# A change to a kernel

A Trainium2 kernel in raw Bass. Each change is traced through the code before it is run; then its result is given, and at the end why.

## The inputs

From the reference program:

~~~python
kernel_name = 'mk_flamingo_gated_d1_seqx_r8_376c1c'
~~~

The reference program's inputs, by name, type and shape:

~~~text
x: float32 [4, 256, 256]
ctx_512: float32 [4, 256, 64]
g_xattn: float32 [1]
g_ffn: float32 [1]
L0_xattn_Wq: float32 [2048, 256]
L0_xattn_w_kc_q: float32 [16, 128, 192]
L0_xattn_w_kc_kv: float32 [16, 128, 64]
L0_xattn_W_qr: float32 [16, 192, 64]
L0_xattn_W_kr: float32 [16, 64, 64]
L0_xattn_Wo: float32 [256, 2048]
L0_ffn_in_gamma: float32 [256]
L0_ffn_in_beta: float32 [256]
L0_ffn_agg_w: float32 [256, 256]
L0_ffn_agg_b: float32 [256]
L0_ffn_pn_gamma: float32 [256]
L0_ffn_pn_beta: float32 [256]
L0_ffn_d1_w: float32 [256, 1024]
L0_ffn_d1_b: float32 [1024]
L0_ffn_d2_w: float32 [1024, 256]
L0_ffn_d2_b: float32 [256]
L0_ffn_bc_w: float32 [256, 256]
L0_ffn_bc_b: float32 [256]
L0_ffn_gate_w: float32 [256, 256]
L0_ffn_gate_b: float32 [256]
L0_ffn_out_gamma: float32 [256]
L0_ffn_out_beta: float32 [256]
~~~

## The kernel

This version passes the check below. Parts that the changes do not touch are left out, as marked.

~~~python
from contextlib import ExitStack
import concourse.bass as bass
from concourse import mybir
F32 = mybir.dt.float32
F32R = mybir.dt.float32r
BF16 = mybir.dt.bfloat16
ALU = mybir.AluOpType
ACT = mybir.ActivationFunctionType
AX = mybir.AxisListType
P = 128
NB, S, D = 4, 256, 256
H, K, DC, DCQ, R = 16, 128, 64, 192, 64
HID = 1024
STEPS = 4
NU = NB * S // P
KB = D // P
LB = S // P
HG = 4
NG = H // HG
JQ = DCQ // 2
HB = HID // P
EPS_BLOCK, EPS_FFN = 1e-5, 1e-6
PROBS_BUFS = 5
OUT_BUFS = 3
Y_BUFS = 2
W_CHUNKS = 8
PARTS = 3
QB = P // NB
SLAB = (1, 0, 2, 3)
WIDE = 66
SLOTS = {
    "load_ident": (6,),
    "load_wkcq": (8, 9, 10, 12, 20, 35, 46, 47),
    "load_wqr": (1, 25, 32, 48),
    "load_wkr": (19,),
    "load_wq": (28, 36, 56, 62),
    "load_x": (13, 51),
    "load_x_rest": (71,),
    "load_rope": (4,),
    "load_ctx": (2,),
    "load_wo": (49, 69),
    "load_wkckv": (68,),
    "load_g": (84,),
    "kv_dup": (43, 66),
    "load_small": (80,),
    "load_vec": (52,),
    "load_ffn": (137,),
    "wkrT": (16, 18),
    "kv_rope": (0,),
    "g_tanh": (97,),
    "kvT": (23, 24),
    "vecT": (118,),
    "wkcqT": (3, 5, 11, 17, 22, 33, 38, 39),
    "qrT": (7, 27, 40, 42),
    "qk": (26, 31, 45, 54),
    "foldAT": (29, 41, 61, 63),
    "foldA": (34, 44, 67, 73),
    "woT": (59, 60, 70, 74, 82, 86, 91, 93),
    "foldB": (79, 81, 99, 100),
    "x_stats": (14, 15, 50, 53, 90, 98, 171, 185),
    "x_norm": (21, 30, 57, 65, 95, 109, 189, 229),
    "xT": (37, 87, 144, 239),
    "gq": (55, 58, 76, 78, 94, 104, 110, 113, 151, 161, 173, 179, 246, 263, 264, 295),
    "smax": (64, 72, 75, 77, 83, 85, 88, 89, 102, 106, 108, 112, 116, 119, 125, 127, 130, 132, 138, 140, 146, 150,
        152, 159, 162, 167, 170, 178, 188, 198, 199, 208, 209, 211, 214, 222, 228, 235, 241, 245, 258, 261, 269,
        270, 275, 281, 282, 287, 288, 292, 294, 304, 308, 314, 316, 324, 328, 330, 345, 350, 352, 356, 358, 359),
    "q_hi_load": (92, 121, 135, 183, 238, 283, 323, 343),
    "shiftT": (96, 133, 163, 216, 249, 300, 333, 364),
    "st": (105, 107, 111, 114, 115, 124, 126, 129, 143, 145, 147, 149, 153, 156, 168, 169, 174, 176, 180, 190,
# ... lines 70 to 88 left out
    "downT": (225, 255, 284, 306),
    "bc": (313,),
    "bc_rows": (337, 338, 340),
    "f_pre": (341, 368, 370, 381, 391, 402, 411, 413),
    "f_norm": (349, 378, 382, 394, 395, 406, 414, 415),
}
def mixed(u):
    return u < NU // 2
def x_tile(u):
    return SLAB[u] if mixed(u) else u
def first_row(u):
    if not mixed(u):
        return 0
    return S - 2 * QB * (1 + u // 2) + QB * (SLAB[u] % 2)
def kv_batch(u, g):
    return g if mixed(u) else u - NU // 2
def smax_order(u):
    return (0, 2, 4, 6, 1, 3, 5, 7) if mixed(u) else (0, 2, 1, 3, 4, 6, 5, 7)
def steps():
    units, pairs, groups, halves = range(NU), range(NU // 2), range(NG), range(2)
    thought = range(STEPS + 1)
    return {
        "load_ident": [()], "load_wkcq": [(g, i) for g in groups for i in halves], "load_wqr": [(g,) for g in groups],
        "load_wkr": [()], "load_wq": [(g,) for g in groups], "load_x": [(U,) for U in halves], "load_x_rest": [()],
        "load_rope": [()], "load_ctx": [()], "load_wo": [(i,) for i in halves], "load_wkckv": [()], "load_g": [()],
        "kv_dup": [(i,) for i in halves], "load_small": [()], "load_vec": [()], "load_ffn": [()],
        "wkrT": [(i,) for i in halves], "kv_rope": [()], "g_tanh": [()], "kvT": [(i,) for i in halves], "vecT": [(0,)],
        "wkcqT": [(g, i) for g in groups for i in halves], "qrT": [(g,) for g in groups], "qk": [(g,) for g in groups],
        "foldAT": [(g,) for g in groups], "foldA": [(g,) for g in groups], "woT": [(i,) for i in range(2 * NG)],
        "foldB": [(g,) for g in groups], "x_stats": [(u,) for u in units], "x_norm": [(u,) for u in units],
        "xT": [(U,) for U in pairs], "gq": [(U, g) for U in pairs for g in groups],
        "smax": [(u, j) for u in units for j in smax_order(u)], "q_hi_load": [(u,) for u in units],
        "shiftT": [(u,) for u in units], "st": [(u, g, lb) for u in units for g in groups for lb in range(LB)],
        "pv": [(u, g) for u in units for g in groups], "ctxT": [(u, i) for u in units for i in halves],
        "out": [(u,) for u in units], "out_rest": [(u,) for u in units], "y_stats": [(u,) for u in units], "y_norm": [(u,) for u in units],
        "yT": [(u,) for u in units], "gate": [(u,) for u in units],
        "w_parts": [(i, c) for i in halves for c in range(W_CHUNKS)],
        "c_stats": [(k,) for k in thought], "c_norm": [(k,) for k in thought],
        "thoughtT": [(k,) for k in range(STEPS + 2)], "agg": [(0,)], "up": [(k,) for k in range(STEPS)],
        "down": [(k,) for k in range(STEPS)], "downT": [(k,) for k in range(STEPS)], "bc": [(0,)],
        "bc_rows": [(i,) for i in range(3)], "f_pre": [(u,) for u in units], "f_norm": [(u,) for u in units],
    }
def make_plan():
    at = [(slot, (name,) + of) for name, all_of in steps().items() for slot, of in zip(SLOTS[name], all_of)]
    return [entry for _, entry in sorted(at)]
RINGS = {
    "max_ring": ("wkrT", "qk", "foldAT", "smax"),
    "score_ring": ("wkcqT", "woT", "st"),
    "ctx_ring": ("qrT", "foldB", "pv"),
    "misc_ring": ("kvT", "xT", "vecT", "foldA", "gq", "shiftT", "ctxT", "out", "yT", "gate", "thoughtT", "agg",
                  "up", "down", "downT", "bc", "bc_rows"),
}
SPLIT = ("kvT", "xT", "foldA", "foldB", "gq", "ctxT")
STATS = ("x_stats", "y_stats", "c_stats", "f_pre")
def gated_cross_attention_ffn(nc, t, out):
# ... lines 144 to 148 left out
    def nth(stages):
        return {e: n + 1 for n, e in enumerate(e for e in plan if e[0] in stages)}
    split_n = nth(SPLIT)
    stats_n = nth(STATS)
    x_norm_n, y_norm_n, c_norm_n = nth(("x_norm",)), nth(("y_norm",)), nth(("c_norm",))
# ... lines 154 to 156 left out
    with ExitStack() as ctx:
        def sb(name, shape, dt=F32, stack=ctx):
            return stack.enter_context(nc.sbuf_tensor(name, shape, dt))
        def sem(name):
            return ctx.enter_context(nc.semaphore(name))
        ps = ctx.enter_context(nc.psum_tensor("ps", [P, 8, 512], F32))
# ... lines 163 to 166 left out
        kv1 = sb("kv1", [P, NB, LB, DC + 1])
        kv_hi2 = sb("kv_hi2", [P, NB, S], F32R)
        kv_lo = sb("kv_lo", [P, NB, S], F32R)
        x = sb("x", [P, NU, D])
# ... lines 171 to 175 left out
        A_lo = sb("A_lo", [P, KB, H * DC], F32R)
        B_hi = sb("B_hi", [P, H // 2, D], F32R)
        B_lo = sb("B_lo", [P, H // 2, D], F32R)
        agg_w = sb("agg_w", [P, KB, D])
# ... lines 180 to 226 left out
        AT = sb("AT", [P, 2, HG // 2, D], F32, stage)
# ... lines 228 to 237 left out
        gt = sb("gt", [P, NU, D])
        row_pick = sb("row_pick", [NB, NB + 1, P])
        split_stage = ExitStack()
        w_rest = sb("w_rest", [P, KB * HID], F32, split_stage)
        split_stage.close()
        bc_all = sb("bc_all", [P, NB + 1, D])
        fin = sb("fin", [P, OUT_BUFS, D])
        fin_in = sb("fin_in", [P, 2, D])
        d1_parts = sb("d1_parts", [P, PARTS, KB, HID], BF16)
        d2_parts = sb("d2_parts", [P, PARTS, HB, D], BF16)
        full = [sem(f"full{i}") for i in range(8)]
        free = [sem(f"free{i}") for i in range(8)]
        hi_done = sem("hi_done")
        ident_in, rope_in, ctx_in, row_pick_in = sem("ident_in"), sem("rope_in"), sem("ctx_in"), sem("row_pick_in")
        x_in = [sem(f"x_in{i}") for i in range(3)]
        wkr_in = sem("wkr_in")
        wqr_in = [sem(f"wqr_in{g}") for g in range(NG)]
        wkcq_in = [sem(f"wkcq_in{i}") for i in range(2 * NG)]
        wq_in = [sem(f"wq_in{g}") for g in range(NG)]
        wo_in = [sem(f"wo_in{i}") for i in range(2)]
        wkckv_in = sem("wkckv_in")
        vec_in, g_in, small_in = sem("vec_in"), sem("g_in"), sem("small_in")
        gate_w_in, agg_w_in, bc_w_in = sem("gate_w_in"), sem("agg_w_in"), sem("bc_w_in")
        d1_in, d2_in = sem("d1_in"), sem("d2_in")
        w_parts_made = sem("w_parts_made")
        kv_dup_in = sem("kv_dup_in")
        thought_parts_made, hid_parts_made = sem("thought_parts_made"), sem("hid_parts_made")
        q_hi_in = [sem(f"q_hi_in{i}") for i in range(2)]
        shift_in = [sem(f"shift_in{i}") for i in range(2)]
        last_in = sem("last_in")
        stored = [sem(f"stored{i}") for i in range(OUT_BUFS)]
        kv_made = sem("kv_made")
        ones_row = sem("ones_row")
        qrT_odd_copied = sem("qrT_odd_copied")
        q_hi_cleared = sem("q_hi_cleared")
        small_cleared = sem("small_cleared")
        g_tanh_made = sem("g_tanh_made")
        out_scaled = sem("out_scaled")
        stats_made = sem("stats_made")
        rstd_made = sem("rstd_made")
        x_normed, y_normed, c_normed = sem("x_normed"), sem("y_normed"), sem("c_normed")
        gated = sem("gated")
        hid_in_made = sem("hid_in_made")
        gelu_made = sem("gelu_made")
        beta_added = sem("beta_added")
        fin_made = sem("fin_made")
        dve_chain, pool_chain = sem("dve_chain"), sem("pool_chain")
        def bank(e):
            return ps[:, place[e], :]
        def claim(pe, e):
            if turn[e]:
                pe.wait_ge(free[place[e]], turn[e])
        def filled(eng, e):
            eng.wait_ge(full[place[e]], turn[e] + 1)
        def taken(eng, e):
            eng.wait_ge(free[place[e]], turn[e] + 1)
        def q_part(U, j, odd, rows):
            n = 2 * NB if mixed(2 * U) else 2
            view = q_split[U % 2][rows, :].rearrange("p (n a two k i q) -> p a two k i n q", n=n, a=2, two=2, k=2, i=2)
            return view[:, j // 2, odd, j % 2]
        def q_from(e, rows):
            n = 2 * NB if mixed(2 * e[1]) else 2
            return bank(e)[rows, :].rearrange("p (i n q) -> p i n q", i=2, n=n)
        def q_rows(u, odd, rows):
            n = NB if mixed(u) else 1
            cols = q_split[u // 2 % 2][rows, u % 2 * H * P:(u % 2 + 1) * H * P]
            return cols.rearrange("p (n two q) -> p n two q", n=2 * n, two=2)[:, :, odd, :]
        def ctx_cols(tile, e):
            _, u, half = e
            if not mixed(u):
                return tile[:, 4 * half:4 * half + 4, :].rearrange("p g q -> p (g q)")
            pair = tile[:, :, 2 * QB * half:2 * QB * (half + 1)]
            return pair.rearrange("p g (b q) -> p b g q", b=2)
        def ctx_from(e):
            if not mixed(e[1]):
                return bank(e)
            return bank(e).rearrange("p (b g q) -> p b g q", b=2, g=H // 2)
        def qrT_cols(g, odd):
            return qrT[:, g % 2, :].rearrange("p (i two k) -> p i two k", two=2, k=P)[:, :, odd, :]
        lower, upper = slice(0, 64), slice(64, 128)
        block = ctx.enter_context(nc.Block())
        @block.sync
        def _(sp):
            def load_slabs(U):
                rows = slice(S - 2 * QB * (U + 1), S - 2 * QB * U)
                src = t["x"][:, rows, :].rearrange("b (s q) d -> b q s d", s=2)
                for b in range(NB):
                    sp.dma_start(x[QB * b:QB * (b + 1), 2 * U:2 * U + 2, :], src[b]).then_inc(x_in[U], 16)
            for e in plan:
# ... lines 327 to 329 left out
                if name == "load_wkcq":
                    _, g, i = e
                    two = slice(HG * g + 2 * i, HG * g + 2 * i + 2)
                    sp.dma_start(wkcq[:, two, :], t["L0_xattn_w_kc_q"].rearrange("h k q -> k h q")[:, two, :]
                                 ).then_inc(wkcq_in[2 * g + i], 16)
                if name == "load_wqr":
                    hs = slice(HG * e[1], HG * (e[1] + 1))
                    sp.dma_start(wqr[:, hs, :, :].rearrange("p h j r -> p h (j r)"),
                                 t["L0_xattn_W_qr"].rearrange("h (p j) r -> p h (j r)", j=2)[:, hs, :]
                                 ).then_inc(wqr_in[e[1]], 16)
                if name == "load_wkr":
                    sp.dma_start(wkr[:, :, :], t["L0_xattn_W_kr"].rearrange("(g two) d r -> (two d) g r", two=2)
                                 ).then_inc(wkr_in, 16)
                if name == "load_wq":
                    hs = slice(HG * e[1], HG * (e[1] + 1))
                    sp.dma_start(wq[:, hs, :], t["L0_xattn_Wq"].rearrange("(h k) m -> k h m", k=K)[:, hs, :]
                                 ).then_inc(wq_in[e[1]], 16)
                if name == "load_x":
                    load_slabs(e[1])
                if name == "load_x_rest":
                    sp.dma_start(x[:, NB:NU, :], t["x"][:, 0:P, :].rearrange("b p d -> p b d")).then_inc(x_in[2], 16)
                if name == "load_rope":
                    sp.dma_start(consts[:, P:], t["consts"][:, P:]).then_inc(rope_in, 16)
                if name == "load_ctx":
                    sp.dma_start(ctxt[:, :, :, :], t["ctx_512"].rearrange("b (l p) d -> p b l d", p=P)
                                 ).then_inc(ctx_in, 16)
                if name == "load_wo":
                    cols = slice(e[1] * H * K // 2, (e[1] + 1) * H * K // 2)
                    sp.dma_start(wo[:, :, cols], t["L0_xattn_Wo"].rearrange("(b p) n -> p b n", p=P)[:, :, cols]
                                 ).then_inc(wo_in[e[1]], 16)
                if name == "load_wkckv":
                    sp.dma_start(wkckv[:, :, :], t["L0_xattn_w_kc_kv"].rearrange("h k d -> k h d")
                                 ).then_inc(wkckv_in, 16)
                if name == "load_g":
                    sp.dma_start(g_raw[:, 0:1], t["g_xattn"].partition_broadcast(P)).then_inc(g_in, 16)
                    sp.dma_start(g_raw[:, 1:2], t["g_ffn"].partition_broadcast(P)).then_inc(g_in, 16)
                if name == "kv_dup":
                    i = e[1]
                    sp.wait_ge(hi_done, split_n[("kvT", i)])
                    sp.dma_start(kv_hi2[64:128, 2 * i:2 * i + 2, :].bitcast(F32),
                                 kv_hi2[0:64, 2 * i:2 * i + 2, :].bitcast(F32)).then_inc(kv_dup_in, 16)
                if name == "load_small":
                    sp.dma_start(out_gamma[:, :], t["L0_ffn_out_gamma"].partition_broadcast(P)).then_inc(small_in, 16)
                    sp.dma_start(out_beta[:, :], t["L0_ffn_out_beta"].partition_broadcast(P)).then_inc(small_in, 16)
                    sp.dma_start(gate_b[:, :], t["L0_ffn_gate_b"].partition_broadcast(P)).then_inc(small_in, 16)
                    sp.dma_start(agg_b[:, :], t["L0_ffn_agg_b"].partition_broadcast(NB)).then_inc(small_in, 16)
                    sp.dma_start(d2_b[:, :], t["L0_ffn_d2_b"].partition_broadcast(NB)).then_inc(small_in, 16)
                    sp.dma_start(bc_b[:, :], t["L0_ffn_bc_b"].partition_broadcast(NB)).then_inc(small_in, 16)
                if name == "load_vec":
                    sp.wait_ge(small_cleared, 1)
                    for i, vec in enumerate(("in_gamma", "in_beta", "pn_gamma", "pn_beta")):
                        sp.dma_start(vec_rows[2 * i:2 * i + 2, :], t["L0_ffn_" + vec].rearrange("(b p) -> b p", p=P)
                                     ).then_inc(vec_in, 16)
                    sp.dma_start(vec_rows[8:16, :], t["L0_ffn_d1_b"].rearrange("(b p) -> b p", p=P)
                                 ).then_inc(vec_in, 16)
                if name == "load_ffn":
                    sp.dma_start(gate_w[:, :, :], t["L0_ffn_gate_w"].rearrange("(b p) n -> p b n", p=P)
                                 ).then_inc(gate_w_in, 16)
                    sp.dma_start(agg_w[:, :, :], t["L0_ffn_agg_w"].rearrange("(b p) n -> p b n", p=P)
                                 ).then_inc(agg_w_in, 16)
                    sp.dma_start(bc_w[:, :, :], t["L0_ffn_bc_w"].rearrange("(b p) n -> p b n", p=P)
                                 ).then_inc(bc_w_in, 16)
                if e == ("st", 0, 0, 0):
                    filled(sp, ("foldA", NG - 1))
                    filled(sp, ("foldB", NG - 1))
                    sp.dma_start(w_rest[:, :].rearrange("p (b n) -> p b n", b=KB),
# ... lines 396 to 401 left out
                if e[0] == "q_hi_load":
                    u = e[1]
                    sp.wait_ge(hi_done, split_n[("gq", u // 2, NG - 1)])
                    if u >= 2:
                        filled(sp, ("st", u - 2, NG - 1, 1))
                    for odd in range(2):
                        src = q_rows(u, odd, slice(64 * odd, 64 * odd + 64))
                        dst = q_hi[0:64, u % 2, :].rearrange("p (n two q) -> p n two q", two=2, n=src.shape[1])
                        sp.dma_start(dst[:, :, odd, :].bitcast(F32), src.bitcast(F32)).then_inc(q_hi_in[u % 2], 16)
# ... lines 411 to 421 left out
                if e[0] == "f_norm":
                    u, n = e[1], f_norm_n[e]
                    sp.wait_ge(fin_made, n)
                    rows = slice(first_row(u), first_row(u) + (QB if mixed(u) else P))
                    dst = out[:, rows, :] if mixed(u) else out[kv_batch(u, 0), rows, :]
                    sp.dma_start(dst, fin[:, (n - 1) % OUT_BUFS, :]).then_inc(stored[(n - 1) % OUT_BUFS], 16)
# ... lines 428 to 430 left out
        def _(pool):
            chained = [0]
            def link(ins):
                chained[0] += 1
                ins.then_inc(pool_chain, 1)
                pool.wait_ge(pool_chain, chained[0])
            link(pool.memset(minus_half[:, :], -0.5))
            link(pool.memset(row_max[:, :, :], 0.0))
            link(pool.memset(thoughtT[:, :, :], 0.0))
            link(pool.memset(down_sumT[:, :, :], 0.0))
            link(pool.memset(thought[:, :], 0.0))
            link(pool.memset(thought_norm[:, :], 0.0))
            pool.memset(vec_rows[:, :], 0.0).then_inc(small_cleared, 1)
            link(pool.memset(kv1[:, :, :, DC:DC + 1], 1.0))
            pool.memset(q_hi[64:P, :, :].bitcast(F32), 0.0).then_inc(q_hi_cleared, 1)
            pool.wait_ge(q_hi_cleared, 1)
            for e in plan:
                if e[0] == "kv_rope":
                    pool.wait_ge(rope_in, 16)
                    pool.wait_ge(ctx_in, 16)
                    half = DC // 2
                    for b in range(NB):
                        kv = kv1[:, b, :, 0:DC]
                        pool.tensor_tensor(kv, ctxt[:, b], rope_cos, ALU.mult)
                        pool.tensor_tensor(rope_t[:, :, 0:half], ctxt[:, b, :, half:DC], rope_sin[:, :, 0:half],
                                           ALU.mult)
                        link(pool.tensor_tensor(rope_t[:, :, half:DC], ctxt[:, b, :, 0:half],
                                                rope_sin[:, :, half:DC], ALU.mult))
                        pool.tensor_tensor(kv, kv, rope_t[:, :, :], ALU.add).then_inc(kv_made, 1)
                        pool.wait_ge(kv_made, b + 1)
                if e[0] in STATS:
                    n = job[e]
                    rows = NB if e[0] == "c_stats" else P
                    eps = EPS_FFN if e[0] in ("c_stats", "f_pre") else EPS_BLOCK
                    pool.wait_ge(stats_made, stats_n[e])
                    link(pool.tensor_scalar(var_eps[0:rows, n:n + 1], mean_var[0:rows, n, 1:2], eps, None, ALU.add))
                    pool.tensor_tensor(rstd[0:rows, n:n + 1], var_eps[0:rows, n:n + 1], minus_half[0:rows, :],
                                       ALU.pow).then_inc(rstd_made, 1)
                if e[0] == "w_parts":
                    _, i, c = e
                    pool.wait_ge(d2_in if i else d1_in, 16)
                    cols = slice(c * KB * HID // W_CHUNKS, (c + 1) * KB * HID // W_CHUNKS)
                    parts = (d2_parts if i else d1_parts)[:, :, :, :].rearrange("p i b n -> p i (b n)")[:, :, cols]
                    link(pool.tensor_copy(parts[:, 0, :], w_rest[:, cols]))
                    link(pool.tensor_tensor(w_rest[:, cols], w_rest[:, cols], parts[:, 0, :], ALU.subtract))
                    link(pool.tensor_copy(parts[:, 1, :], w_rest[:, cols]))
                    pool.tensor_tensor(parts[:, 2, :], w_rest[:, cols], parts[:, 1, :], ALU.subtract
                                       ).then_inc(w_parts_made, 1)
                if e == ("out", 0):
                    pool.wait_ge(g_tanh_made, 1)
                    pool.wait_ge(small_in, 16 * 6)
                    pool.tensor_scalar(out_gamma[:, :], out_gamma[:, :], g_tanh[:, 1:2], None, ALU.mult
                                       ).then_inc(out_scaled, 1)
                    link(pool.tensor_scalar(out_beta[:, :], out_beta[:, :], g_tanh[:, 1:2], None, ALU.mult))
                if e[0] == "f_pre":
                    xu = x[:, x_tile(e[1]), :]
                    pool.tensor_tensor(xu, xu, out_beta[:, :], ALU.add).then_inc(beta_added, 1)
        @block.scalar
        def _(act):
            for e in plan:
                name = e[0]
                if name == "g_tanh":
                    act.wait_ge(g_in, 32)
                    act.activation(g_tanh[:, :], g_raw[:, :], ACT.Tanh).then_inc(g_tanh_made, 1)
                if name == "kvT":
                    filled(act, e)
                    bs = slice(2 * e[1], 2 * e[1] + 2)
                    act.activation(kv_hi2[0:64, bs, :].rearrange("p b l -> p (b l)"), bank(e)[0:64, :], ACT.Copy
                                   ).then_inc(hi_done, 1)
                if name == "xT":
                    filled(act, e)
                    act.activation(xT_hi[:, :, :].rearrange("p k q -> p (k q)"), bank(e), ACT.Copy
                                   ).then_inc(hi_done, 1)
                if name == "wkrT":
                    filled(act, e)
                    act.activation(wkrT[:, 512 * e[1]:512 * e[1] + 512], bank(e)[0:R, :], ACT.Copy
                                   ).then_inc(free[place[e]], 1)
                if name == "wkcqT" and e[2] == 0:
                    filled(act, e)
                    act.activation(wkcqT[:, e[1] % 2, 0:2].rearrange("p h j k -> p (h j k)"), bank(e)[0:JQ, :],
                                   ACT.Copy).then_inc(free[place[e]], 1)
                if name == "qrT":
                    filled(act, e)
                    act.activation(qrT_cols(e[1], 1), bank(e)[upper, 0:HG // 2 * P].rearrange("p (i k) -> p i k", k=P),
                                   ACT.Copy).then_inc(qrT_odd_copied, 1)
                if name == "qk":
                    filled(act, e)
                    act.activation(qk[:, e[1] % 2, :], bank(e)[:, 0:HG * DC], ACT.Copy).then_inc(free[place[e]], 1)
                if name == "foldAT":
                    filled(act, e)
                    act.activation(AT[:, e[1] % 2].rearrange("p g m -> p (g m)"), bank(e), ACT.Copy
                                   ).then_inc(free[place[e]], 1)
                if name == "foldA":
                    filled(act, e)
                    cols = slice(HG * DC * e[1], HG * DC * (e[1] + 1))
                    act.activation(A_hi[:, :, cols], bank(e).rearrange("p (k n) -> p k n", k=KB), ACT.Copy
                                   ).then_inc(hi_done, 1)
                if name == "woT" and e[1] % 2 == 0:
                    filled(act, e)
                    act.activation(woT[:, e[1] % 4].rearrange("p h m -> p (h m)"), bank(e), ACT.Copy
                                   ).then_inc(free[place[e]], 1)
                if name == "foldB":
                    filled(act, e)
                    act.activation(B_hi[:, 2 * e[1]:2 * e[1] + 2, :].rearrange("p g m -> p (g m)"), bank(e), ACT.Copy
                                   ).then_inc(hi_done, 1)
                if name == "gq":
                    _, U, j = e
                    filled(act, e)
                    act.activation(q_part(U, j, 0, lower), q_from(e, lower), ACT.Copy)
                    act.activation(q_part(U, j, 1, upper), q_from(e, upper), ACT.Copy).then_inc(hi_done, 1)
                if name == "shiftT":
                    filled(act, e)
                    act.activation(shift[:, e[1] % 2, :], bank(e)[0:H, 0:P], ACT.Copy, scale=-1.0
                                   ).then_inc(free[place[e]], 1)
                if name == "st":
# ... lines 546 to 552 left out
                if name == "ctxT":
                    filled(act, e)
                    act.activation(ctx_cols(ctxT_hi, e), ctx_from(e), ACT.Copy).then_inc(hi_done, 1)
                if name == "yT":
                    filled(act, e)
                    act.activation(yT[:, :, :].rearrange("p k q -> p (k q)"), bank(e)[:, 0:KB * P], ACT.Copy
                                   ).then_inc(free[place[e]], 1)
                if name == "gate":
# ... lines 561 to 566 left out
                if name == "bc_rows":
                    filled(act, e)
                    bs = slice(2 * e[1], min(2 * e[1] + 2, NB + 1))
                    act.activation(bc_all[:, bs, :].rearrange("p b d -> p (b d)"), bank(e)[:, 0:D * (bs.stop - bs.start)],
                                   ACT.Copy).then_inc(free[place[e]], 1)
        @block.vector
        def _(dve):
            chained = [0]
            def link(ins):
                chained[0] += 1
                ins.then_inc(dve_chain, 1)
                dve.wait_ge(dve_chain, chained[0])
            def stats(rows, src, e):
                if stats_n[e] > 1:
                    dve.wait_ge(stats_made, stats_n[e] - 1)
                link(dve.bn_stats(bn6[0:rows, 0, :], src))
                dve.bn_aggr(mean_var[0:rows, job[e], :], bn6[0:rows, 0, :]).then_inc(stats_made, 1)
            def normalise(rows, dst, src, e):
                n = job[e]
                dve.wait_ge(rstd_made, stats_n[e])
                return dve.tensor_scalar(dst, src, mean_var[0:rows, n, 0:1], rstd[0:rows, n:n + 1], ALU.subtract,
                                         ALU.mult)
            def bf16_parts(parts, rest, src):
                link(dve.tensor_copy(parts[:, :, 0:NB], src))
                link(dve.tensor_tensor(rest, src, parts[:, :, 0:NB], ALU.subtract))
                link(dve.tensor_copy(parts[:, :, NB:2 * NB], rest))
                return dve.tensor_tensor(parts[:, :, 2 * NB:3 * NB], rest, parts[:, :, NB:2 * NB], ALU.subtract)
            dve.wait_ge(small_cleared, 1)
            link(dve.memset(kv_lo[64:P, :, :].bitcast(F32), 0.0))
            dve.memset(kv_lo[64:65, :, :].bitcast(F32), 1.0).then_inc(ones_row, 1)
            for e in plan:
                name = e[0]
                if name == "x_stats":
                    u = e[1]
                    if u in (0, 2):
                        dve.wait_ge(x_in[u // 2], 16 * NB)
                    if u == NB:
                        dve.wait_ge(x_in[2], 16)
                    stats(P, x[:, x_tile(u), :], e)
                if name == "x_norm":
                    u = e[1]
                    normalise(P, xn[:, u % 2, :], x[:, x_tile(u), :], ("x_stats", u)).then_inc(x_normed, 1)
                if name == "kvT":
                    dve.wait_ge(hi_done, split_n[e])
                    bs = slice(2 * e[1], 2 * e[1] + 2)
                    dve.tensor_tensor(kv_lo[0:64, bs, :].rearrange("p b l -> p (b l)"), bank(e)[0:64, :],
                                      kv_hi2[0:64, bs, :].rearrange("p b l -> p (b l)").bitcast(F32), ALU.subtract
                                      ).then_inc(free[place[e]], 1)
                if name == "xT":
                    dve.wait_ge(hi_done, split_n[e])
                    dve.tensor_tensor(xT_lo[:, :, :].rearrange("p k q -> p (k q)"), bank(e),
                                      xT_hi[:, :, :].rearrange("p k q -> p (k q)").bitcast(F32), ALU.subtract
                                      ).then_inc(free[place[e]], 1)
# ... lines 620 to 623 left out
                if name == "qrT":
                    dve.wait_ge(qrT_odd_copied, e[1] + 1)
                    filled(dve, e)
                    dve.tensor_copy(qrT_cols(e[1], 0), bank(e)[lower, 0:HG // 2 * P].rearrange("p (i k) -> p i k", k=P)
                                    ).then_inc(free[place[e]], 1)
                if name == "foldA":
                    dve.wait_ge(hi_done, split_n[e])
                    cols = slice(HG * DC * e[1], HG * DC * (e[1] + 1))
                    dve.tensor_tensor(A_lo[:, :, cols], bank(e).rearrange("p (k n) -> p k n", k=KB),
                                      A_hi[:, :, cols].bitcast(F32), ALU.subtract).then_inc(free[place[e]], 1)
# ... lines 634 to 637 left out
                if name == "foldB":
                    dve.wait_ge(hi_done, split_n[e])
                    gs = slice(2 * e[1], 2 * e[1] + 2)
                    dve.tensor_tensor(B_lo[:, gs, :].rearrange("p g m -> p (g m)"), bank(e),
                                      B_hi[:, gs, :].rearrange("p g m -> p (g m)").bitcast(F32), ALU.subtract
                                      ).then_inc(free[place[e]], 1)
                if name == "vecT":
                    filled(dve, e)
                    dve.tensor_copy(vecs[:, :], bank(e)[:, 0:16]).then_inc(free[place[e]], 1)
                if name == "gq":
                    _, U, j = e
                    dve.wait_ge(hi_done, split_n[e])
                    dve.tensor_tensor(q_part(U, j, 0, upper), q_from(e, lower), q_part(U, j, 0, lower).bitcast(F32),
                                      ALU.subtract)
                    dve.tensor_tensor(q_part(U, j, 1, lower), q_from(e, upper), q_part(U, j, 1, upper).bitcast(F32),
                                      ALU.subtract).then_inc(free[place[e]], 1)
                if name == "smax":
# ... lines 655 to 670 left out
                if name == "ctxT":
                    dve.wait_ge(hi_done, split_n[e])
                    dve.tensor_tensor(ctx_cols(ctxT_lo, e), ctx_from(e), ctx_cols(ctxT_hi, e).bitcast(F32),
                                      ALU.subtract).then_inc(free[place[e]], 1)
# ... lines 675 to 758 left out
                        dve.wait_ge(out_scaled, 1)
                        for i in range(3):
                            taken(dve, ("bc_rows", i))
                    bc = bc_all[:, NB if mixed(u) else kv_batch(u, 0), :]
                    link(dve.scalar_tensor_tensor(gt[:, u, :], gt[:, u, :], 1.0, bc, ALU.add, ALU.mult))
                    link(dve.tensor_tensor(fin_in[:, u % 2, :], fin_in[:, u % 2, :], gt[:, u, :], ALU.add))
                    stats(P, fin_in[:, u % 2, :], e)
                if name == "f_norm":
                    u, n = e[1], f_norm_n[e]
                    if n > OUT_BUFS:
                        dve.wait_ge(stored[(n - 1) % OUT_BUFS], 16 * ((n - 1) // OUT_BUFS))
                    f, i = fin[:, (n - 1) % OUT_BUFS, :], job[("f_pre", u)]
                    dve.wait_ge(stats_made, stats_n[("f_pre", u)])
                    link(dve.scalar_tensor_tensor(f, fin_in[:, u % 2, :], mean_var[:, i, 0:1], out_gamma[:, :],
                                                  ALU.subtract, ALU.mult))
                    dve.wait_ge(rstd_made, stats_n[("f_pre", u)])
                    dve.wait_ge(beta_added, u + 1)
                    dve.scalar_tensor_tensor(f, f, rstd[:, i:i + 1], x[:, x_tile(u), :], ALU.mult, ALU.add
                                             ).then_inc(fin_made, 1)
        @block.tensor
        def _(pe):
            def split_product(dst, a_hi, a_lo, b_hi, b_lo, first, last):
                pe.matmul(dst, a_hi, b_lo, start=first, stop=False)
                pe.matmul(dst, a_hi, b_hi, start=False, stop=False)
                return pe.matmul(dst, a_lo, b_hi, start=False, stop=last)
            pe.wait_ge(ident_in, 16)
            for e in plan:
                name = e[0]
                done = full[place[e]] if e in place else None
                if e in place:
                    claim(pe, e)
                if name == "kvT":
                    pe.wait_ge(kv_made, 2 * e[1] + 2)
                    for i in range(2 * LB):
                        b, lb = 2 * e[1] + i // LB, i % LB
                        ins = pe.transpose(bank(e)[0:DC + 1, i * P:(i + 1) * P], kv1[:, b, lb, :], ident)
                    ins.then_inc(done, 1)
                if name == "xT":
                    U = e[1]
                    pe.wait_ge(x_normed, 2 * U + 2)
                    for kb in range(KB):
                        for i in range(2):
                            ins = pe.transpose(bank(e)[:, kb * 2 * P + i * P:kb * 2 * P + (i + 1) * P],
                                               xn[:, i, kb * P:(kb + 1) * P], ident)
                    ins.then_inc(done, 1)
                if name == "wkrT":
                    pe.wait_ge(wkr_in, 16)
                    for i in range(4):
                        ins = pe.transpose(bank(e)[0:R, i * P:(i + 1) * P], wkr[:, 4 * e[1] + i, :], ident)
                    ins.then_inc(done, 1)
                if name == "wkcqT":
# ... lines 810 to 828 left out
                if name == "qk":
# ... lines 830 to 834 left out
                    for hh in range(HG):
                        h = HG * g + hh
                        for k in (0, 64):
                            ins = pe.matmul(bank(e)[k:k + 64, hh * DC:(hh + 1) * DC],
                                            qrT[:, g % 2, hh * P + k:hh * P + k + 64],
                                            wkrT[:, h * DC:(h + 1) * DC], start=True, stop=True)
                    ins.then_inc(done, 1)
                if name == "foldAT":
# ... lines 843 to 845 left out
                    for hh in range(HG):
                        ins = pe.matmul(bank(e)[64 * (hh % 2):64 * (hh % 2) + 64, hh // 2 * D:(hh // 2 + 1) * D],
                                        qk[:, g % 2, hh * DC:(hh + 1) * DC], wq[:, HG * g + hh, :],
                                        start=True, stop=True)
                    ins.then_inc(done, 1)
                if name == "foldA":
# ... lines 852 to 867 left out
                if name == "foldB":
# ... lines 869 to 871 left out
                    taken(pe, ("woT", 2 * i + 1))
                    for hh in range(HG):
                        h = HG * i + hh
                        ins = pe.matmul(bank(e)[64 * (hh % 2):64 * (hh % 2) + 64, hh // 2 * D:(hh // 2 + 1) * D],
                                        wkckv[:, h, :], woT[:, h // 2 % 4, hh % 2, :], start=True, stop=True)
                    ins.then_inc(done, 1)
                if name == "vecT":
                    pe.wait_ge(vec_in, 16 * 5)
                    pe.transpose(bank(e)[:, 0:WIDE], vec_rows[:, :], ident[0:WIDE, 0:WIDE]).then_inc(done, 1)
                if name == "gq":
                    _, U, j = e
                    taken(pe, ("foldA", j))
                    taken(pe, ("xT", U))
                    for i in range(2):
                        c = (2 * j + i) * P
                        for kb in range(KB):
                            ins = split_product(bank(e)[:, i * 2 * P:(i + 1) * 2 * P], A_hi[:, kb, c:c + P],
                                                A_lo[:, kb, c:c + P], xT_hi[:, kb, :], xT_lo[:, kb, :],
                                                kb == 0, kb == KB - 1)
                    ins.then_inc(done, 1)
                if name == "smax":
                    _, s, j = e
                    if j == 0 and s == 0:
                        taken(pe, ("kvT", 0))
                        taken(pe, ("kvT", 1))
                        pe.wait_ge(kv_dup_in, 32)
                    if s % 2 == 0 and mixed(s) and j < 2:
                        taken(pe, ("gq", s // 2, 2 * j))
                        taken(pe, ("gq", s // 2, 2 * j + 1))
                    if s % 2 == 0 and not mixed(s) and j % 4 < 2:
                        taken(pe, ("gq", s // 2, 2 * (j // 4) + j % 2))
                    for i in range(2):
                        c = (s % 2 * H + 2 * j + i) * P
                        ins = pe.matmul(bank(e)[:, i * S:(i + 1) * S], q_split[s // 2 % 2][:, c:c + P],
                                        kv_hi2[:, kv_batch(s, j // 2), :], start=True, stop=True)
                    ins.then_inc(done, 1)
                if name == "shiftT":
                    s = e[1]
                    taken(pe, ("smax", s, smax_order(s)[6]))
                    taken(pe, ("smax", s, smax_order(s)[7]))
                    pe.transpose(bank(e)[0:WIDE, 0:P], row_max[:, s % 2, :], ident).then_inc(done, 1)
                if name == "st":
                    _, u, g, lb = e
                    U = u // 2
                    q = slice((u % 2 * NG + g) * HG * P, (u % 2 * NG + g + 1) * HG * P)
                    b, ls = kv_batch(u, g), slice(lb * P, (lb + 1) * P)
                    if g == 0 and lb == 0:
                        pe.wait_ge(q_hi_in[u % 2], 32 * (u // 2 + 1))
                        pe.wait_ge(shift_in[u % 2], 16 * (u // 2 + 1))
                        if u == 0:
                            pe.wait_ge(ones_row, 1)
                    pe.matmul(bank(e), kv_lo[:, b, ls], q_hi[:, u % 2, g * HG * P:(g + 1) * HG * P],
                              start=True, stop=False)
                    pe.matmul(bank(e), kv_hi2[:, b, ls], q_split[U % 2][:, q], start=False, stop=True
                              ).then_inc(done, 1)
                if name == "pv":
# ... lines 928 to 946 left out
                if name == "out":
# ... lines 948 to 954 left out
                    for i in range(H // 4):
                        split_product(bank(e)[:, 0:D], ctxT_hi[:, i, :], ctxT_lo[:, i, :], B_hi[:, i, :],
                                      B_lo[:, i, :], i == 0, False)
                if name == "out_rest":
# ... lines 959 to 961 left out
                    for i in range(H // 4, H // 2):
                        ins = split_product(bank(out_e)[:, 0:D], ctxT_hi[:, i, :], ctxT_lo[:, i, :], B_hi[:, i, :],
                                            B_lo[:, i, :], False, i == H // 2 - 1)
                    ins.then_inc(full[place[out_e]], 1)
# ... lines 966 to 1028 left out
                if name == "bc_rows":
                    taken(pe, ("bc", 0))
                    pe.wait_ge(row_pick_in, 16)
                    for i in range(2 if e[1] < 2 else 1):
                        ins = pe.matmul(bank(e)[:, i * D:(i + 1) * D], row_pick[:, 2 * e[1] + i, :], bc4[:, :],
                                        start=True, stop=True)
                    ins.then_inc(done, 1)
_INS = ["x", "ctx_512", "g_xattn", "g_ffn", "L0_xattn_Wq", "L0_xattn_w_kc_q", "L0_xattn_w_kc_kv", "L0_xattn_W_qr",
# ... lines 1037 to 1047 left out
    def by_partition(table):
        return table.reshape(LB, P, DC).transpose(1, 0, 2).reshape(P, LB * DC)
# ... lines 1050 to 1053 left out
def kernel(**inputs):
# ... lines 1055 to 1060 left out
    for name, a in {**given, **shape_constants()}.items():
        arrays[f"in_{name}"] = a
        aps[name] = nc.dram_tensor(f"in_{name}", a.shape, mybir.dt.from_np(a.dtype), kind="ExternalInput").ap()
    out = nc.dram_tensor("out_x", (NB, S, D), F32, kind="ExternalOutput").ap()
# ... lines 1065 to 1068 left out
~~~

## The check

Each version is built for the chip and then run in the instruction-level simulator with its race detector on. The run must end, and the outputs must be finite and agree with the reference within bounds. A version can fail by a data race, a semaphore race, a deadlock, NaN or inf, wrong values, a read of memory that it has not written, or a refusal by the build. The simulator fills memory that was never written with NaN and refuses most reads of bytes that still belong to an earlier tile.

## Change 1, to the kernel above

~~~diff
--- before.py
+++ after.py
@@ -28,6 +28,7 @@
 QB = P // NB
 SLAB = (1, 0, 2, 3)
 WIDE = 66
+WARM = 5
 SLOTS = {
     "load_ident": (6,),
     "load_wkcq": (8, 9, 10, 12, 20, 35, 46, 47),
@@ -260,7 +261,7 @@
         gate_w_in, agg_w_in, bc_w_in = sem("gate_w_in"), sem("agg_w_in"), sem("bc_w_in")
         d1_in, d2_in = sem("d1_in"), sem("d2_in")
         w_parts_made = sem("w_parts_made")
-        kv_dup_in = sem("kv_dup_in")
+        kv_dup_made = sem("kv_dup_made")
         thought_parts_made, hid_parts_made = sem("thought_parts_made"), sem("hid_parts_made")
         q_hi_in = [sem(f"q_hi_in{i}") for i in range(2)]
         shift_in = [sem(f"shift_in{i}") for i in range(2)]
@@ -268,6 +269,7 @@
         stored = [sem(f"stored{i}") for i in range(OUT_BUFS)]
         kv_made = sem("kv_made")
         ones_row = sem("ones_row")
+        warm_cleared = sem("warm_cleared")
         qrT_odd_copied = sem("qrT_odd_copied")
         q_hi_cleared = sem("q_hi_cleared")
         small_cleared = sem("small_cleared")
@@ -363,11 +365,6 @@
                 if name == "load_g":
                     sp.dma_start(g_raw[:, 0:1], t["g_xattn"].partition_broadcast(P)).then_inc(g_in, 16)
                     sp.dma_start(g_raw[:, 1:2], t["g_ffn"].partition_broadcast(P)).then_inc(g_in, 16)
-                if name == "kv_dup":
-                    i = e[1]
-                    sp.wait_ge(hi_done, split_n[("kvT", i)])
-                    sp.dma_start(kv_hi2[64:128, 2 * i:2 * i + 2, :].bitcast(F32),
-                                 kv_hi2[0:64, 2 * i:2 * i + 2, :].bitcast(F32)).then_inc(kv_dup_in, 16)
                 if name == "load_small":
                     sp.dma_start(out_gamma[:, :], t["L0_ffn_out_gamma"].partition_broadcast(P)).then_inc(small_in, 16)
                     sp.dma_start(out_beta[:, :], t["L0_ffn_out_beta"].partition_broadcast(P)).then_inc(small_in, 16)
@@ -458,6 +455,11 @@
                                                 rope_sin[:, :, half:DC], ALU.mult))
                         pool.tensor_tensor(kv, kv, rope_t[:, :, :], ALU.add).then_inc(kv_made, 1)
                         pool.wait_ge(kv_made, b + 1)
+                if e[0] == "kv_dup":
+                    bs = slice(2 * e[1], 2 * e[1] + 2)
+                    pool.wait_ge(hi_done, split_n[("kvT", e[1])])
+                    pool.tensor_copy(kv_hi2[64:128, bs, :], kv_hi2[0:64, bs, :].bitcast(F32)
+                                     ).then_inc(kv_dup_made, 1)
                 if e[0] in STATS:
                     n = job[e]
                     rows = NB if e[0] == "c_stats" else P
@@ -591,6 +593,7 @@
                 link(dve.tensor_tensor(rest, src, parts[:, :, 0:NB], ALU.subtract))
                 link(dve.tensor_copy(parts[:, :, NB:2 * NB], rest))
                 return dve.tensor_tensor(parts[:, :, 2 * NB:3 * NB], rest, parts[:, :, NB:2 * NB], ALU.subtract)
+            dve.memset(B_hi[:, 0:2, :].bitcast(F32), 0.0).then_inc(warm_cleared, 1)
             dve.wait_ge(small_cleared, 1)
             link(dve.memset(kv_lo[64:P, :, :].bitcast(F32), 0.0))
             dve.memset(kv_lo[64:65, :, :].bitcast(F32), 1.0).then_inc(ones_row, 1)
@@ -781,6 +784,9 @@
                 pe.matmul(dst, a_hi, b_lo, start=first, stop=False)
                 pe.matmul(dst, a_hi, b_hi, start=False, stop=False)
                 return pe.matmul(dst, a_lo, b_hi, start=False, stop=last)
+            pe.wait_ge(warm_cleared, 1)
+            for _ in range(WARM):
+                pe.matmul(ps[:, 7, 0:D], B_hi[:, 0, 0:P].bitcast(F32), B_hi[:, 1, :].bitcast(F32), start=True, stop=True)
             pe.wait_ge(ident_in, 16)
             for e in plan:
                 name = e[0]
@@ -894,7 +900,7 @@
                     if j == 0 and s == 0:
                         taken(pe, ("kvT", 0))
                         taken(pe, ("kvT", 1))
-                        pe.wait_ge(kv_dup_in, 32)
+                        pe.wait_ge(kv_dup_made, 2)
                     if s % 2 == 0 and mixed(s) and j < 2:
                         taken(pe, ("gq", s // 2, 2 * j))
                         taken(pe, ("gq", s // 2, 2 * j + 1))
~~~

### Trace

1. The hunks in order.
- `WARM = 5`: a new constant, a trip count.
- `kv_dup_in` becomes `kv_dup_made`; `warm_cleared` is a new semaphore.
- Sync block: the `kv_dup` DMA and its wait on `hi_done` are removed.
- GpSimd block: a `tensor_copy` from `kv_hi2[0:64, bs, :]` to `kv_hi2[64:128, bs, :]`, waiting on `hi_done`, incrementing `kv_dup_made` by 1.
- Vector block: a memset of `B_hi[:, 0:2, :]`, incrementing `warm_cleared`.
- Tensor block: a wait on `warm_cleared`, five matmuls into `ps[:, 7, 0:D]` from `B_hi`.
- Tensor block: `smax` waits on `kv_dup_made >= 2` in place of `kv_dup_in >= 32`.

2. Counts on `kv_dup_made`. `kv_dup` has two entries, slots 43 and 66. Entry 0 copies batches 0:2 and makes 1; entry 1 copies 2:4 and makes 2. The wait for 2 is the full count from one engine, so no partial set of increments meets it. `smax_order(0)` starts with 0, so the wait sits in the first `smax`, slot 64.

3. Can slot 64 on TensorE wait for slot 66 on GpSimd? GpSimd entries before 66: `kv_rope` 0, `x_stats` 14 and 15, `kv_dup` 43, `x_stats` 50 and 53. The `x_stats` entries wait on `stats_made`, 3 and 4 for the last two, raised by VectorE at slots 50 and 53. Those follow VectorE work at slots below 53, which needs only TensorE and ScalarE work below 64. Both `kv_dup` entries wait on `hi_done` for `kvT` at slots 23 and 24. `SPLIT` entries in slot order start 23, 24, 34, so the values are 1 and 2, raised by the ScalarE copies that write `kv_hi2[0:64, bs, :]`. Nothing here depends on slot 64: no cycle.

4. Does entry 0 at slot 43 block an earlier need? GpSimd reaches it after `x_stats` 15; `hi_done >= 1` needs `kvT` 0, which needs `kv_made >= 2` from slot 0. Already raised.

5. The waits removed from the sync queue: `hi_done >= 1` at slot 43, `hi_done >= 2` at slot 66. Later sync entries, up to slot 84, are `load_wkcq` 46, 47, `load_wqr` 48, `load_wo` 49, 69, `load_x` 51, `load_vec` 52, `load_wq` 56, 62, `load_wkckv` 68, `load_x_rest` 71, `load_small` 80, `load_g` 84. Each printed one fills a region for the first time, and `load_vec` keeps `sp.wait_ge(small_cleared, 1)`. The reuse of staged space at `("st", 0, 0, 0)` keeps its two `filled` waits. Whether any destination aliases `ctxt` or `rope_t` is in allocation lines left out. The printed lines show no dependence on the lost waits.

6. Concurrent accesses to `kv_hi2`. VectorE's `kvT` reads `kv_hi2[0:64, bs, :]`; the GpSimd copy reads the same bytes: read beside read. Partitions 64:128 have the copy as only writer, and the readers `smax` and `st` come on TensorE after the wait for 2. Ordered.

7. GpSimd neighbours. The copy's input comes from ScalarE under a semaphore, and no other GpSimd instruction touches `kv_hi2`, so the warning in the Trainium skill, "GPSIMD Engine Reference", about consecutive instructions not being a barrier between cores does not bite here.

8. Is the copy legal as a partition move? Input starts at partition 0, output at 64, 64 partitions each, free size 2 × 256. The same page says core k owns partitions 16k to 16k+15 for ordinary compute, which raises the question of an input on cores 0–3 and an output on cores 4–7. Each operand carries its own start address, and both starts are multiples of 32. Whether the build refuses differing starts for a single-input GpSimd copy, the Trainium skill does not say; the start-partition refusal it records concerns two-input Vector instructions' inputs. This stays an open risk of H, not shown by any printed line.

9. Dtypes of the copy. Input is viewed as `F32`, output keeps `F32R`. The values were already written as `F32R` by ScalarE's copy, so a second conversion has a rounded value to start from and should leave it as it is. Whether GpSimd may write `F32R` is not stated; a second small risk of H.

10. The memset of `B_hi[:, 0:2, :]` against the real writer. `foldB` 0 (slot 79) on ScalarE writes `B_hi[:, 0:2, :]` after `filled(act, e)`. Chain: memset → `warm_cleared` → TensorE wait → `foldB` matmuls → `full` increment → ScalarE. Write after write is ordered.

11. The warm matmuls read `B_hi[:, 0, 0:P]` and `B_hi[:, 1, :]`, both inside the memset, so no unwritten byte is read. Shapes: stationary 128 × 128, moving 128 × 256, output 128 × 256 fp32, half of bank 7. Both operands are fp32 views. Is the read ordered before ScalarE's overwrite at slot 79? The matmuls carry no increment, but the Trainium skill, "PSUM — Partial Sum Buffer", states that matmuls start and complete in program order. The increment on the last `foldB` 0 matmul therefore follows them, and ScalarE waits for it.

12. Bank 7. `place` is built in lines left out; some ring may use the bank. Its first user has turn 0 and skips `claim`. Its writes are TensorE instructions after the warm ones in program order, and its readers wait on `full[7]`, directly or through `hi_done` and ScalarE, raised by the last of those writes. The warm matmuls touch neither `full` nor `free`, so turns are unchanged. A row-tile collision would need a first user on another row tile in the same tiling mode as a warm matmul; the warm ones span all 128 rows, which leaves no other row tile in their mode. So no such collision is possible here.

13. Written-bits and data left in bank 7. The warm matmuls leave zeros in columns 0:256 with bits set. Printed groups begin with `start=True` or `first`, or are transposes; `out_rest` continues `out`'s group. Accumulating onto zero would give the same value in any case.

14. Does `B_hi` share bytes with staged tiles? It is allocated on `ctx`, before `stage` tensors such as `AT`, so the early memset hits only its own bytes. VectorE's neighbours, the `kv_lo` memsets, touch another tensor.

15. Weighing. No step found an unordered pair, an ambiguous count or a cycle. No fault is certain. The possible ones rank: a refusal of the GpSimd copy for its partition shift or `F32R` output, or of the fp32 view of `B_hi` (H), met at build; then a race report on the unsignalled warm matmuls (B). The riskiest new access is the GpSimd write of `kv_hi2[64:128, bs, :]`, closed on its input side by `pool.wait_ge(hi_done, split_n[("kvT", e[1])])` and on its output side by `pe.wait_ge(kv_dup_made, 2)`. The version is expected to pass.

Verdict before the run: it passes the check (chance of passing: 66 in 100).

### Result

The version failed with a data race.

~~~text
RaceCondition: Serialization hazard (Pool instruction with Q7 core 4 writing SBUF partitions 64-79 then Pool instruction with Q7 core 0 writing SBUF partitions 64-79): the earlier instruction is Pool instruction #34 and engine Pool is only synchronized with Pool instructions through #33 when the current instruction issues; two Q7 cores both reading, or both writing, the same 16 SBUF partitions at the same time can corrupt data and hang the Pool engine (seen on trn2 hardware). Make the Pool engine wait for the earlier instruction's completion before it issues the current one.
Earlier instruction:
I-227 :  PL TensorTensor wait:S[pool_chain]>=13 out=[dt.float32@rstd_set+1:[[29, 128], [1, 1]]] in=[dt.float32@var_eps_set+1:[[29, 128], [1, 1]], dt.float32@minus_half_set:[[1, 128], [1, 1]]] op=AluOpType.pow  update:S[rstd_made]++1
Current instruction:
I-229 :  PL TensorCopy wait:S[hi_done]>=1 out=[dt.float32r@kv_hi2_set+65536:[[1024, 64], [1, 512]]] in=[dt.float32@kv_hi2_set:[[1024, 64], [1, 512]]]  update:S[kv_dup_made]++1
~~~

## Trying a fix

The message sets the second statistic's `ALU.pow` (`rstd` column +1, partitions 64-79 on core 4) against the `tensor_copy` into `kv_hi2[64:128]`. The copy's operand starts at partition 64, so its core 0 writes 64-79. At slot 43 GpSimd has run `x_stats` 14 and 15; `link` waits for each `tensor_scalar`, but the `pow` raises `rstd_made`, which only VectorE awaits. `hi_done` orders ScalarE, not this `pow`. The added copy set it off; step 7 looked only at `kv_hi2`. The slip recurs after each copy, where a full-width GpSimd instruction can follow, and before slot 66, behind statistic 53. A repair needs completion waits on both sides. Waiting after every `pow` uses the existing `stats_n` count and covers both copies; `kv_dup_made` covers what follows.

~~~diff
--- before.py
+++ after.py
@@ -461,4 +461,5 @@
                     pool.tensor_copy(kv_hi2[64:128, bs, :], kv_hi2[0:64, bs, :].bitcast(F32)
                                      ).then_inc(kv_dup_made, 1)
+                    pool.wait_ge(kv_dup_made, e[1] + 1)
                 if e[0] in STATS:
                     n = job[e]
@@ -469,4 +470,5 @@
                     pool.tensor_tensor(rstd[0:rows, n:n + 1], var_eps[0:rows, n:n + 1], minus_half[0:rows, :],
                                        ALU.pow).then_inc(rstd_made, 1)
+                    pool.wait_ge(rstd_made, stats_n[e])
                 if e[0] == "w_parts":
                     _, i, c = e
~~~

Before the copies `rstd_made` must reach 2 and 4, the counts of finished statistics; afterwards `kv_dup_made` must reach 1 and 2. Each wait follows its own increment on GpSimd, so none can close a cycle, and no space is added. VectorE and TensorE keep their counts. The remaining risk is a hidden second fault: the warm matmuls in bank 7, whose users are left out, or the copy's `F32R` output. Both look sound, so a pass is likely. Chance of passing: 85 in 100.

The patched version passed the check.

The pass confirms that the waits close the reported pair and that the copy and warm matmuls pass the check; it was not run on a chip. The patch keeps the whole change but over-orders: GpSimd now waits after every `pow`, though the copies need only the last `pow` before slot 43 and the last one before slot 66. The try's "recurs after each copy" is wrong for the second copy. The next GpSimd entry with a printed slot, `x_stats` 90, waits for `stats_made`, which VectorE raises there only after its `gq` entries at slots 76 and 78. Those wait, through `hi_done` and ScalarE, for TensorE work that follows `pe.wait_ge(kv_dup_made, 2)` at slot 64. The second `kv_dup_made` wait on GpSimd is therefore not needed either. No run tested the `kv_dup_made` wait alone.

## Why change 1 failed

The rule is the message's: two Q7 cores must not both read, or both write, the same 16 partitions at once, whatever the tensor. In a GpSimd compute instruction the cores are counted from the operand's start partition.

The unwaited `pow` stands in the passing kernel, where the GpSimd instructions printed in the plan loop all start at partition 0. The one printed memset that starts at 64, of `q_hi`, has a `link` before it and the wait on `q_hi_cleared` after it. The message reports corruption and hangs on trn2; the chip was not run.

The trace in hindsight. Step 7 went wrong: "no other GpSimd instruction touches `kv_hi2`, so the warning ... does not bite here." It tested for shared bytes and never named the neighbour, although step 3 had listed `x_stats` 15 directly before `kv_dup` 43. Step 3's "needs only TensorE and ScalarE work below 64" left out the `x_norm` entries at slots 21 and 30, where VectorE waits for `rstd_made` from GpSimd slots 14 and 15; its finding of no cycle holds.

Step 8 saw "an input on cores 0–3 and an output on cores 4–7" but took it only as a question of refusal by the build; the build accepted the shift and the `F32R` output, so the H risks of steps 8 and 9 were empty. The split itself was false: counted from each operand's start partition, cores 0–3 handle both the input at 0 and the output at 64.

Step 15's "No step found an unordered pair" followed from the gap in step 7. The same step called the copy "closed" by its waits on `hi_done` and `kv_dup_made`, but neither made GpSimd wait for the `pow`. Its second suspicion, the unsignalled warm matmuls, was unfounded: they stand unchanged in the patched version, which passed.

To carry over. When GpSimd instructions have operands that start on different partitions, count the cores from each start. Where two different cores would both read, or both write, the same 16 partitions, check that a wait, direct or through other engines, or an explicit drain puts the earlier instruction's completion before the later one's issue, even where they touch other tensors.
